# A change to a kernel

A Trainium2 kernel in raw Bass. Each change is traced through the code before it is run; then its result is given, and at the end why.

## The inputs

The reference program's inputs, by name, type and shape:

~~~text
L0_attn_a_x: float32 [8, 256, 256]
L0_attn_a_q_a_w: float32 [192, 256]
L0_attn_a_q_b_w: float32 [2048, 192]
L0_attn_a_kv_a_w: float32 [128, 256]
L0_attn_a_kv_b_w: float32 [3072, 64]
L0_attn_a_o_w: float32 [256, 2048]
L0_attn_b_wq: float32 [256, 16, 128]
L0_attn_b_wk: float32 [256, 16, 128]
L0_attn_b_wv: float32 [256, 16, 128]
L0_attn_b_wo: float32 [16, 128, 256]
L0_ffn_Wg: float32 [8, 256, 256]
L0_ffn_Wu: float32 [8, 256, 256]
L0_ffn_Wd: float32 [8, 256, 256]
L0_ffn_Wr: float32 [256, 8]
L0_ffn_temperature: float32 [1]
~~~

## The kernel

This version passes the check below. Parts that the changes do not touch are left out, as marked.

~~~python
from contextlib import ExitStack
import concourse.bass as bass
from concourse import mybir
import numpy as np
ALU = mybir.AluOpType
ACT = mybir.ActivationFunctionType
# ... lines 7 to 13 stand in the diff
NT = N // P
KD = D // P
G = 512
NG = N // G
TG = G // P
BG = G // T
H = 16
HP = H // 2
QR, KVR, ROT, NOPE, VD = 192, 64, 64, 64, 128
E, F = 8, 256
EPS = 1e-5
GOLDEN_CENTER = 1.0 / np.e
GOLDEN_LOWER = 0.5 - np.log(4.0 / 3.0)
LOGIT_LOWER = float(np.log(GOLDEN_LOWER / (1.0 - GOLDEN_LOWER)))
# ... lines 28 to 34 stand in the diff
    pass
def norm_signals(nc, ctx, c, name):
    sem = lambda n: ctx.enter_context(nc.semaphore(f"{name}_{n}"))
    v = Core()
    v.moments, v.meanvar, v.shifted, v.rstd, v.normed = c.moments, c.meanvar, c.shifted, c.rstd, c.normed
    v.stats_done, v.var_done, v.rstd_done = sem("stats_done"), sem("var_done"), sem("rstd_done")
    v.normed_done, v.turned, v.hi_done, v.lo_done = sem("normed_done"), sem("turned"), sem("hi_done"), sem("lo_done")
    return v
def norm_stats(nc, c, v, dve, s):
    for i in range(TG):
        nc.vector.bn_stats(v.moments[:, i, :], c.x[:, s * TG + i, :]).then_inc(v.stats_done, 1)
    dve.wait_ge(v.stats_done, (2 * s + 1) * TG)
    for i in range(TG):
        nc.vector.bn_aggr(v.meanvar[:, s % 2, i, :], v.moments[:, i, :]).then_inc(v.stats_done, 1)
    dve.wait_ge(v.stats_done, (2 * s + 2) * TG)
    nc.vector.tensor_scalar(v.shifted[:, s % 2], v.meanvar[:, s % 2, :, 1], EPS, None, ALU.add).then_inc(v.var_done, 1)
def norm_rstd(nc, c, v, pool, s):
    pool.wait_ge(v.var_done, s + 1)
    nc.gpsimd.tensor_tensor(v.rstd[:, s % 2], v.shifted[:, s % 2], c.minus_half[:], ALU.pow).then_inc(v.rstd_done, 1)
def norm_rows(nc, c, v, dve, s):
    dve.wait_ge(v.rstd_done, s + 1)
    after(dve, v.turned, KD * s)
    for i in range(TG):
        ins = nc.vector.tensor_scalar(v.normed[:, i, :], c.x[:, s * TG + i, :], v.meanvar[:, s % 2, i, 0:1], v.rstd[:, s % 2, i:i + 1], ALU.subtract, ALU.mult)
# ... lines 59 to 80 left out
def opening(nc, c, name, a, x, const, small, temperature, order, weights, stage, stage_in):
    with ExitStack() as ctx:
        sem = lambda n: ctx.enter_context(nc.semaphore(f"{name}_{n}"))
        sb = lambda n, s, d=F32: ctx.enter_context(nc.sbuf_tensor(f"{name}_{n}", s, d))
        small_in = sb("small_in", [P, KD, S_COLS])
        swapped = sb("swapped", [P, 2, G])
# ... lines 87 to 91 left out
        rope_read, swap_done, sin_done, rotated = sem("rope_read"), sem("swap_done"), sem("sin_done"), sem("rotated")
        keys_hi, keys_lo, turned, values_done = sem("keys_hi"), sem("keys_lo"), sem("turned"), sem("values_done")
        fold_ready, fold_hi = sem("fold_ready"), sem("fold_hi")
        norm, norm_banks = norm_signals(nc, ctx, c, "norm1"), [c.ps[:, 0, :], c.ps[:, 1, :]]
# ... lines 96 to 101 left out
        def _(sp):
            tiles = lambda s: slice(s * TG, (s + 1) * TG)
            rows = x.rearrange("(t p) d -> p t d", p=P)
# ... lines 105 to 114 left out
        def _(pe):
# ... lines 116 to 119 left out
            def project(s, parts):
                pe.wait_ge(norm.lo_done, KD * (s + 1))
                if s == 0:
                    pe.wait_ge(small_lo, 1)
                for m, out, read, count, ready in ((0, Q1, q1_lo, s, q1_ready), (1, Q2, q2_lo, s, q2_ready), (2, KEYS(s), swap_done, s - 1, keys_ready))[parts]:
                    after(pe, read, count)
                    col = slice(m * P, (m + 1) * P)
                    for k in range(KD):
                        ins = matmul3(nc, out, (c.sh[:, k, col], c.sl[:, k, col]), (c.xh[:, k, slot(s)], c.xl[:, k, slot(s)]), k == 0, k == KD - 1)
                    ins.then_inc(ready, 1)
# ... lines 130 to 151 left out
        def _(act):
            def split_small():
# ... lines 154 to 156 left out
                nc.scalar.copy(c.wr[:, :, 0:E], small_in[:, :, S_WR:S_WR + E]).then_inc(small_hi, 1)
            def queries(s):
                act.wait_ge(q1_ready, s + 1)
                nc.scalar.copy(a.q1h[:, slot(s)], Q1).then_inc(q1_hi, 1)
                act.wait_ge(q2_ready, s + 1)
                nc.scalar.copy(a.q2[:, slot(s)], Q2).then_inc(q2_hi, 1)
                act.wait_ge(rope_read, s + 1)
                after(act, rotated, s - 1)
                swap_a(nc, KEYS(s), swapped[:, s % 2, :]).then_inc(swap_done, 1)
            def keys_values(s):
                act.wait_ge(rotated, s + 1)
                nc.scalar.copy(a.kh[:, slot(s)], a.keys[:, slot(s)]).then_inc(keys_hi, 1)
                act.wait_ge(turned, s + 1)
                nc.scalar.copy(a.values[:, s * TG:(s + 1) * TG, :], TURNED(s).rearrange("p (t d) -> p t d", d=KVR)).then_inc(values_done, 1)
# ... lines 171 to 175 left out
                queries(s)
                if s >= 1:
                    keys_values(s - 1)
            for h, bank in ((0, Q1), (1, Q2)):
# ... lines 180 to 187 stand in the diff
                dve.wait_ge(x_in[s], 16)
                norm_stats(nc, c, norm, dve, s)
            def split_small():
                dve.wait_ge(small_hi, 1)
                nc.vector.tensor_tensor(c.sl[:], small_in[:, :, 0:S_WR], c.sh[:].bitcast(F32), ALU.subtract)
                nc.vector.tensor_tensor(c.wr[:, :, E:2 * E], small_in[:, :, S_WR:S_WR + E], c.wr[:, :, 0:E].bitcast(F32), ALU.subtract).then_inc(small_lo, 1)
            def queries(s):
                dve.wait_ge(q1_hi, s + 1)
                nc.vector.tensor_tensor(a.q1l[:, slot(s)], Q1, a.q1h[:, slot(s)].bitcast(F32), ALU.subtract).then_inc(q1_lo, 1)
                dve.wait_ge(q2_hi, s + 1)
                nc.vector.tensor_tensor(a.q2[64:128, slot(s)], Q2[64:128], a.q2[64:128, slot(s)].bitcast(F32), ALU.subtract).then_inc(q2_lo, 1)
                dve.wait_ge(keys_ready, s + 1)
                times_table(nc.vector, c, a.keys[:, slot(s)], KEYS(s), ALL_ROWS, C_COSA).then_inc(rope_read, 1)
# ... lines 201 to 224 left out
        def _(pool):
            def rotate(s):
                pool.wait_ge(swap_done, s + 1)
                after(pool, keys_lo, s - 1)
                rows = swapped[64:128, s % 2, :]
# ... lines 230 to 250 left out
        ins = nc.tensor.matmul(bank[:, m * KVR:(m + 1) * KVR], stage[r, A_PASS + m * P:A_PASS + (m + 1) * P], stage[r, A_K:A_K + KVR], start=True, stop=True)
# ... lines 252 to 257 left out
        ins = nc.scalar.copy(upper, source)
# ... lines 259 to 261 left out
        ins = nc.vector.tensor_tensor(lower, source, upper.bitcast(F32), ALU.subtract)
# ... lines 263 to 266 left out
ALL_ROWS, ROT_ROWS = slice(0, P), slice(64, P)
# ... lines 268 to 271 left out
def swap_a(nc, src, swapped):
    nc.scalar.copy(swapped[64:96], src[96:128])
    return nc.scalar.copy(swapped[96:128], src[64:96])
# ... lines 275 to 277 left out
def times_table(engine, c, out, src, rows, col):
    return engine.tensor_tensor(by_batch(out), by_batch(src), table(c, rows, col), ALU.mult)
def after(engine, semaphore, count):
    if not isinstance(count, int) or count > 0:
        engine.wait_ge(semaphore, count)
PAIRS = 4
def moved(it, s, j, by):
    at = PAIRS * s + j + by
    return it + at // (PAIRS * NG), at // PAIRS % NG, at % PAIRS
def attention_a(nc, c, name, a, weights, stage, stage_in, norm, ahead):
    with ExitStack() as ctx:
        sem = lambda n: ctx.enter_context(nc.semaphore(f"{name}_{n}"))
        sb = lambda n, s, d=F32: ctx.enter_context(nc.sbuf_tensor(f"{name}_{n}", s, d))
        wh, wl = a.wh, a.wl
        woh, wol = sb("woh", [P, D], F32R), sb("wol", [P, D], F32R)
        raw = sb("raw", [P, 2, G])
        qh, ql = sb("qh", [P, 2, 2, G], F32R), sb("ql", [P, 2, 2, G], F32R)
        swapped = sb("swapped", [P, 2, G])
        negmax, total, inv = sb("negmax", [P, PAIRS, 2]), sb("total", [P, 2, TG, 2]), sb("inv", [P, TG, 2])
        probs = sb("probs", [P, PAIRS, 2, T])
        probsT = sb("probsT", [P, PAIRS, 2, T])
        wide, spread, mixed = sb("wide", [P, TG, 2, KVR]), sb("spread", [P, G]), sb("mixed", [P, G])
        mh, ml = sb("mh", [P, 2, G], F32R), sb("ml", [P, 2, G], F32R)
# ... lines 301 to 309 stand in the diff
        MIX = c.ps[:, 5, :]
        OUT = c.ps[:, 7, :]
        folded_out = OUT[:, 0:D]
        LAST = (HP - 1, NG - 1, PAIRS - 1)
        slot_no = lambda it, s: it * NG + s
        pair_no = lambda it, s, j: (it * NG + s) * PAIRS + j
        turn_no = lambda it, s, j: (it * NG + s) * (PAIRS + 1) + j
        batch_head = lambda j: (j // 2, j % 2)
        norm_banks = [PROJ(0), PROJ(1)]
        block = ctx.enter_context(nc.Block())
# ... lines 320 to 338 stand in the diff
            def project(it, s, h):
# ... lines 340 to 346 stand in the diff
                nc.tensor.matmul(out, wh[:, 0, h, :], a.q1l[:, g], start=False, stop=False)
                nc.tensor.matmul(out, wl[:, 1, h, :], a.q2[:, g], start=False, stop=False)
                nc.tensor.matmul(out, wh[:, 1, h, :], a.q2[:, g], start=False, stop=False)
                nc.tensor.matmul(out, wh[:, 0, h, :], a.q1h[:, g], start=False, stop=True).then_inc(proj_ready, 1)
            def scores(it, s, j):
                g = pair_no(it, s, j)
                b, h = batch_head(j)
                if b == 0:
                    pe.wait_ge(q_lo, 2 * slot_no(it, s) + h + 1)
                after(pe, exp_done, g - 1)
                keys = slice(s * G + b * T, s * G + (b + 1) * T)
                for q in range(2):
                    rows = slice(b * T + q * P, b * T + (q + 1) * P)
                    ins = matmul3(nc, S(j)[:, q * T:(q + 1) * T], (qh[:, s % 2, h, rows], ql[:, s % 2, h, rows]), (a.kh[:, keys], a.kl[:, keys]), True, True)
                ins.then_inc(scores_ready, 1)
            def turn(it, s, j):
                u = turn_no(it, s, j)
                pe.wait_ge(exp_done, pair_no(it, s, j) + 1)
# ... lines 365 to 369 left out
                ins.then_inc(turned, 1)
            def turn_inverse(it, s):
                n = slot_no(it, s)
                pe.wait_ge(wide_done, n + 1)
                after(pe, taken, turn_no(it, s, PAIRS) - 1)
                out = TURN(s + PAIRS)
                for t in range(TG):
                    ins = nc.tensor.transpose(out[:, t * P:(t + 1) * P], wide[:, t].rearrange("p h d -> p (h d)"), c.ident)
                ins.then_inc(turned, 1)
            def mix(it, s):
                n = slot_no(it, s)
                pe.wait_ge(taken, turn_no(it, s, PAIRS - 1) + 1)
# ... lines 382 to 387 left out
            def output(it, s, i, bank=OUT):
                n = slot_no(it, s)
                if i == 0:
                    pe.wait_ge(mix_lo, n + 1)
                    if s == 0:
                        pe.wait_ge(wo_lo, it + 1)
                if bank is OUT:
                    after(pe, out_added, 2 * n + i)
                else:
                    pe.wait_ge(exp_done, PAIRS * NG * HP)
                for t in range(2):
                    tok = slice((2 * i + t) * P, (2 * i + t + 1) * P)
                    ins = matmul3(nc, bank[:, t * D:(t + 1) * D], (mh[:, s % 2, tok], ml[:, s % 2, tok]), (woh[:], wol[:]), True, True)
# ... lines 401 to 427 stand in the diff
                    for j in range(PAIRS):
                        step(it, s, j)
            project(0, 0, 0)
            project(0, 0, 1)
            project(0, 1, 0)
            project(0, 1, 1)
            scores(0, 0, 0)
# ... lines 435 to 442 left out
            output(HP - 1, NG - 1, 1, S(1))
            norm_turn(nc, c, norm, pe, 2, norm_banks)
        @block.scalar
        def _(act):
            def fold_query(it, h):
                act.wait_ge(fold_ready, 2 * it + h - 1)
                fold_upper(nc, PROJ(h), stage, wh, h).then_inc(fold_hi, 1)
# ... lines 450 to 460 stand in the diff
                if not (isinstance(n, int) and n == 0):
                    act.wait_ge(turned, turn_no(it, s, j) - PAIRS)
                after(act, inv_done, n - 1)
                for q in range(2):
                    ins = nc.scalar.activation(probs[:, j, q, :], S(j)[:, q * T:(q + 1) * T], ACT.Exp, bias=negmax[:, j, q:q + 1], accum_out=total[:, s % 2, 2 * b + q, h:h + 1])
                ins.then_inc(exp_done, 1)
            def take_turned(it, s, j):
                act.wait_ge(turned, turn_no(it, s, j) + 1)
                after(act, pv_done, slot_no(it, s))
                nc.scalar.copy(probsT[:, j].rearrange("p k t -> p (k t)"), TURN(s + j)).then_inc(taken, 1)
            def take_inverse(it, s):
                act.wait_ge(turned, turn_no(it, s, PAIRS) + 1)
                after(act, mixed_done, slot_no(it, s))
                nc.scalar.copy(spread[:], TURN(s + PAIRS)).then_inc(taken, 1)
            def mixed_hi(it, s):
                n = slot_no(it, s)
                act.wait_ge(mixed_done, n + 1)
                after(act, out_ready, 2 * (n - 1))
                nc.scalar.copy(mh[:, s % 2, :], mixed[:]).then_inc(mix_hi, 1)
# ... lines 480 to 508 stand in the diff
            with act.Fori(1, HP - 1) as it:
                head_pair(it)
            head_pair(HP - 1)
            mixed_hi(HP - 1, NG - 1)
# ... lines 513 to 515 left out
        def _(dve):
            def fold_query(it, h):
                dve.wait_ge(fold_hi, 2 * it + h - 1)
                fold_lower(nc, PROJ(h), stage, wh, wl, h).then_inc(fold_lo, 1)
            def fold_output(it):
                dve.wait_ge(wo_hi, it + 1)
                nc.vector.tensor_tensor(wol[:], folded_out, woh[:].bitcast(F32), ALU.subtract).then_inc(wo_lo, 1)
            def rope(it, s, h):
# ... lines 524 to 573 stand in the diff
                    normalise_stats(s - 2)
                if last and s >= 2 and j == 3:
                    norm_rows(nc, c, norm, dve, s - 2)
                if last and s == 3 and j == 1:
                    norm_lo(nc, c, norm, dve, 0, norm_banks)
            def normalise_stats(s):
                dve.wait_ge(out_added, 2 * slot_no(HP - 1, s) + 2)
                norm_stats(nc, c, norm, dve, s)
            def head_pair(it):
# ... lines 583 to 591 stand in the diff
            with dve.Fori(1, HP - 1) as it:
                head_pair(it)
# ... lines 594 to 600 stand in the diff
            add_out(HP - 1, NG - 1, 0, S(0))
            add_out(HP - 1, NG - 1, 1, S(1))
            normalise_stats(NG - 1)
# ... lines 604 to 626 stand in the diff
    with ExitStack() as ctx:
        sem = lambda n: ctx.enter_context(nc.semaphore(f"{name}_{n}"))
        sb = lambda n, s, d=F32: ctx.enter_context(nc.sbuf_tensor(f"{name}_{n}", s, d))
        wh, wl = sb("wh", [P, 3, KD, 2 * P], F32R), sb("wl", [P, 3, KD, 2 * P], F32R)
        woh, wol = sb("woh", [P, 2, D], F32R), sb("wol", [P, 2, D], F32R)
        qk = sb("qk", [P, 2, 4, G])
        swapped = sb("swapped", [P, 2, G])
        values = sb("values", [P, 2, TG, 2 * P])
        negmax, total, inv = (sb(n, [P, PAIRS, 2]) for n in ("negmax", "total", "inv"))
        probs, probsT = sb("probs", [P, PAIRS, W]), sb("probsT", [P, 2, W])
        mh, ml = sb("mh", [P, 2, 2, G], F32R), sb("ml", [P, 2, 2, G], F32R)
        w_hi, w_lo, wo_hi, wo_lo = sem("w_hi"), sem("w_lo"), sem("wo_hi"), sem("wo_lo")
        proj_ready, rope_read, rotated, values_done = sem("proj_ready"), sem("rope_read"), sem("rotated"), sem("values_done")
        scores_ready, maxed, exp_done, inv_done, scaled = sem("scores_ready"), sem("maxed"), sem("exp_done"), sem("inv_done"), sem("scaled")
        turned, probsT_done, pv_done, mix_hi, mix_lo = sem("turned"), sem("probsT_done"), sem("pv_done"), sem("mix_hi"), sem("mix_lo")
        vproj_ready, out_ready, out_added = sem("vproj_ready"), sem("out_ready"), sem("out_added")
        swap_done, sin_done = sem("swap_done"), sem("sin_done")
        S = lambda j: c.ps[:, j % 2, :]
        TURN = c.ps[:, 2, 0:W]
        PROJ = lambda i: c.ps[:, 3 + i % 2, :]
        MIX = lambda h: c.ps[:, 5 + h, :]
        OUT = c.ps[:, 7, :]
        span = [slice(0, P), slice(P, W)]
# ... lines 650 to 652 left out
        slot_no = lambda it, s: it * NG + s
        pair_no = lambda it, s, j: (it * NG + s) * PAIRS + j
# ... lines 655 to 658 left out
        def _(sp):
            fetch(sp, ahead)
            with sp.Fori(1, HP) as it:
# ... lines 662 to 664 left out
                sp.dma_start(wo_stage[:], w_out[bass.ds(it, 1)].squeeze(0)).then_inc(wo_in, 16)
        @block.tensor
        def _(pe):
            def project(it, s, i):
                n = slot_no(it, s)
                if i == 0 and s == 0:
                    pe.wait_ge(w_lo, 2 * it + 1)
                if i >= 2:
                    pe.wait_ge(rope_read, 4 * n + i - 1)
                    pe.wait_ge(swap_done, 4 * n + i - 1)
                else:
                    after(pe, values_done, 2 * n + i - 1)
                col = slice((i // 2) * P, (i // 2) * P + P)
                g = slice(s * G, (s + 1) * G)
                for k in range(KD):
                    ins = matmul3(nc, PROJ(i), (wh[:, i % 2, k, col], wl[:, i % 2, k, col]), (c.xh[:, k, g], c.xl[:, k, g]), k == 0, k == KD - 1)
                ins.then_inc(proj_ready, 1)
            def project_values(it, s, i):
# ... lines 683 to 685 left out
                pe.wait_ge(rope_read, 4 * n + 3 + i)
                pe.wait_ge(swap_done, 4 * n + 3 + i)
                for t in range(2):
                    tok = slice(s * G + (2 * i + t) * P, s * G + (2 * i + t + 1) * P)
                    for k in range(KD):
                        ins = matmul3(nc, PROJ(i)[:, t * 2 * P:(t + 1) * 2 * P], (c.xh[:, k, tok], c.xl[:, k, tok]), (wh[:, 2, k, :], wl[:, 2, k, :]), k == 0, k == KD - 1)
                ins.then_inc(vproj_ready, 1)
            def scores(it, s, j):
                g = pair_no(it, s, j)
# ... lines 695 to 705 stand in the diff
                pe.wait_ge(scaled, g + 1)
                after(pe, probsT_done, g)
                for i in range(3):
                    ins = nc.tensor.transpose(TURN[:, i * P:(i + 1) * P], probs[:, j, i * P:(i + 1) * P], c.ident)
                ins.then_inc(turned, 1)
            def mix(it, s, j):
                n, g = slot_no(it, s), pair_no(it, s, j)
# ... lines 713 to 721 left out
                nc.tensor.matmul(out[:, P:T], v(1), probsT[:, j % 2, T:W], start=False, stop=True).then_inc(pv_done, 1)
            def output(it, s, i, bank=OUT):
                n = slot_no(it, s)
                if i == 0:
                    pe.wait_ge(mix_lo, 2 * n + 2)
# ... lines 727 to 730 left out
                else:
                    pe.wait_ge(exp_done, PAIRS * NG * HP)
# ... lines 733 to 737 left out
            def step(it, s, j):
                first, last = it == 0 if isinstance(it, int) else False, it == HP - 1 if isinstance(it, int) else False
# ... lines 740 to 744 left out
                nxt = moved(it, s, 0, PAIRS)[:2]
# ... lines 746 to 758 left out
            def head_pair(it):
                for s in range(NG):
                    for j in range(PAIRS):
                        step(it, s, j)
# ... lines 763 to 786 left out
        def _(act):
            def split_hi(it, part):
                act.wait_ge(stage_in, 16 * (it + 1))
# ... lines 790 to 793 left out
                nc.scalar.copy(flat(wh[:, parts[part]]), flat(stage[:, parts[part]])).then_inc(w_hi, 1)
            def split_wo(it):
                act.wait_ge(wo_in, 16 * (it + 1))
                after(act, out_ready, 2 * NG * it)
                nc.scalar.copy(woh[:], wo_stage[:]).then_inc(wo_hi, 1)
            def swap(it, s, i):
                m = 4 * slot_no(it, s) + i
                act.wait_ge(rope_read, m + 1)
                after(act, rotated, m - 1)
                swap_b(nc, PROJ(i), swapped[:, i % 2, :]).then_inc(swap_done, 1)
# ... lines 804 to 812 stand in the diff
                act.wait_ge(turned, g + 1)
                after(act, pv_done, g - 1)
                nc.scalar.copy(probsT[:, j % 2, :], TURN).then_inc(probsT_done, 1)
            def take_values(it, s, i):
                n = slot_no(it, s)
                act.wait_ge(vproj_ready, 2 * n + i + 1)
                after(act, pv_done, PAIRS * (n - 1))
                nc.scalar.copy(values[:, s % 2, 2 * i:2 * i + 2, :], PROJ(i).rearrange("p (t d) -> p t d", t=2)).then_inc(values_done, 1)
            def mixed_hi(it, s, h):
                n = slot_no(it, s)
                act.wait_ge(pv_done, PAIRS * n + 2 * h + 2)
                after(act, out_ready, 2 * (n - 1))
                nc.scalar.copy(mh[:, s % 2, h, :], MIX(h)).then_inc(mix_hi, 1)
            def step(it, s, j):
                first, last = it == 0 if isinstance(it, int) else False, it == HP - 1 if isinstance(it, int) else False
# ... lines 828 to 848 left out
            def head_pair(it):
                for s in range(NG):
                    for j in range(PAIRS):
                        step(it, s, j)
# ... lines 853 to 874 left out
        def _(dve):
            def split_lo(it, part):
                dve.wait_ge(w_hi, 2 * it + part + 1)
                nc.vector.tensor_tensor(flat(wl[:, parts[part]]), flat(stage[:, parts[part]]), flat(wh[:, parts[part]]).bitcast(F32), ALU.subtract).then_inc(w_lo, 1)
            def split_wo(it):
                dve.wait_ge(wo_hi, it + 1)
                nc.vector.tensor_tensor(wol[:], wo_stage[:], woh[:].bitcast(F32), ALU.subtract).then_inc(wo_lo, 1)
            def rope(it, s, i):
                m = 4 * slot_no(it, s) + i
# ... lines 884 to 892 stand in the diff
                dve.wait_ge(exp_done, g + 1)
                nc.vector.reciprocal(inv[:, j, :], total[:, j, :]).then_inc(inv_done, 1)
                dve.wait_ge(inv_done, g + 1)
                for q in range(2):
                    ins = nc.vector.tensor_scalar(probs[:, j, span[q]], probs[:, j, span[q]], inv[:, j, q:q + 1], None, ALU.mult)
                ins.then_inc(scaled, 1)
            def mixed_lo(it, s, h):
                n = slot_no(it, s)
                dve.wait_ge(mix_hi, 2 * n + h + 1)
                nc.vector.tensor_tensor(ml[:, s % 2, h, :], MIX(h), mh[:, s % 2, h, :].bitcast(F32), ALU.subtract).then_inc(mix_lo, 1)
            def add_out(it, s, i, bank=OUT):
                dve.wait_ge(out_ready, 2 * slot_no(it, s) + i + 1)
                t = s * TG + 2 * i
                nc.vector.tensor_tensor(c.x[:, t:t + 2, :], bank.rearrange("p (t d) -> p t d", d=D), c.x[:, t:t + 2, :], ALU.add).then_inc(out_added, 1)
            def step(it, s, j):
                first, last = it == 0 if isinstance(it, int) else False, it == HP - 1 if isinstance(it, int) else False
# ... lines 909 to 939 left out
            def normalise_stats(s):
                dve.wait_ge(out_added, 2 * slot_no(HP - 1, s) + 2)
                norm_stats(nc, c, norm, dve, s)
            def head_pair(it):
                for s in range(NG):
                    for j in range(PAIRS):
                        step(it, s, j)
# ... lines 947 to 951 left out
            for i in range(4):
                rope(0, 0, i)
            norm_lo(nc, c, own_norm, dve, 2, own_banks)
            norm_rows(nc, c, own_norm, dve, 3)
            norm_lo(nc, c, own_norm, dve, 3, own_banks)
            rope(0, 1, 0)
            rope(0, 1, 1)
# ... lines 959 to 968 stand in the diff
            norm_lo(nc, c, norm, dve, 1, norm_banks)
            norm_rows(nc, c, norm, dve, NG - 2)
            add_out(HP - 1, NG - 1, 0, S(0))
            add_out(HP - 1, NG - 1, 1, S(1))
# ... lines 973 to 975 left out
        def _(pool):
            norm_rstd(nc, c, own_norm, pool, 2)
            norm_rstd(nc, c, own_norm, pool, 3)
            pool.wait_ge(own_norm.rstd_done, NG)
            with pool.Fori(0, HP) as it:
                for s in range(NG):
                    for i in range(4):
                        m = 4 * (it * NG + s) + i
                        pool.wait_ge(swap_done, m + 1)
                        rows, other = qk[:, s % 2, i, :], swapped[:, i % 2, :]
                        times_table(nc.gpsimd, c, other, other, ALL_ROWS, C_SINB).then_inc(sin_done, 1)
                        pool.wait_ge(sin_done, m + 1)
                        pool.wait_ge(rope_read, m + 1)
                        nc.gpsimd.tensor_tensor(rows, rows, other, ALU.add).then_inc(rotated, 1)
            for s in range(NG):
                norm_rstd(nc, c, norm, pool, s)
def experts(nc, c, name, weights, stage, stage_in, own_norm, ahead=(), norm=None, result=None):
    with ExitStack() as ctx:
        sem = lambda n: ctx.enter_context(nc.semaphore(f"{name}_{n}"))
        sb = lambda n, s, d=F32: ctx.enter_context(nc.sbuf_tensor(f"{name}_{n}", s, d))
# ... lines 996 to 1009 left out
        out_ready, out_added, stored = sem("out_ready"), sem("out_added"), sem("stored")
        GATE = lambda m: c.ps[:, 2 * m, :]
        UP = lambda m: c.ps[:, 2 * m + 1, :]
        OUT = lambda i: c.ps[:, 4 + i, :].rearrange("p (t d) -> p t d", d=D)
# ... lines 1014 to 1040 left out
        def _(pe):
# ... lines 1042 to 1083 left out
            def turn(it, first, last):
                for e in range(2):
                    for s in range(NG):
                        nxt = (it, e, s + 1) if s + 1 < NG else (it, 1, 0) if e == 0 else (it + 1, 0, 0)
# ... lines 1088 to 1150 left out
        def _(dve):
# ... lines 1152 to 1214 left out
            def add_out(it, e, s):
                n = 8 * it + 4 * e + s
                if s == 0:
                    dve.wait_ge(col_done, 2 * it + e + 1)
                for i in range(2):
                    dve.wait_ge(out_ready, 2 * n + i + 1)
                    for t in range(2):
                        at = s * TG + 2 * i + t
                        ins = nc.vector.scalar_tensor_tensor(out=c.x[:, at, :], in0=OUT(i)[:, t, :], scalar=col[:, e, at:at + 1], in1=c.x[:, at, :], op0=ALU.mult, op1=ALU.add)
                    ins.then_inc(out_added, 1)
# ... lines 1225 to 1264 left out
def hybrid_kernel(nc, x, const, order, small, temperature, wa, wb_qkv, wb_out, wf, out):
    with ExitStack() as ctx:
        sb = lambda n, s, d=F32: ctx.enter_context(nc.sbuf_tensor(n, s, d))
        c = Core()
        c.x = sb("x", [P, NT, D])
# ... lines 1270 to 1276 stand in the diff
        c.wr = sb("wr", [P, KD, P], F32R)
        c.minus_half = sb("minus_half", [P, TG])
        a_stage = sb("a_stage", [P, A_COLS])
        b_stage = sb("b_stage", [P, 3, KD, 2 * P])
# ... lines 1281 to 1284 left out
        stored = [ctx.enter_context(nc.semaphore(f"stored_{s}")) for s in range(NG)]
# ... lines 1286 to 1289 left out
        c.ps = ctx.enter_context(nc.psum_tensor("ps", [P, 8, 512], F32))
# ... lines 1291 to 1302 left out
def constants():
    const = np.zeros((P, C_COLS), np.float32)
# ... lines 1305 to 1313 left out
    freqs = np.power(np.float32(10000.0), -np.arange(half, dtype=np.float32) / half).astype(np.float32)
    rad = (pos[None, :] * freqs[:, None]).astype(np.float32)
    mult = np.float32((1.0 / 128.0) ** 0.5)
    for r in (0, 64):
        const[r:r + 64, C_COSB:C_COSB + T] = np.cos(rad) * mult
# ... lines 1319 to 1325 stand in the diff
    import numpy as _np
    import concourse.bacc as _bacc
    from concourse import mybir as _mybir
    from concourse.bass_utils import run_bass_kernel_spmd as _run
    w = {k: _np.asarray(v) for k, v in inputs.items()}
    const, order = constants()
# ... lines 1332 to 1364 left out
~~~

## The check

Each version is built for the chip and then run in the instruction-level simulator with its race detector on. The run must end, and the outputs must be finite and agree with the reference within bounds. A version can fail by a data race, a semaphore race, a deadlock, NaN or inf, wrong values, a read of memory that it has not written, or a refusal by the build. The simulator fills memory that was never written with NaN and refuses most reads of bytes that still belong to an earlier tile.

## Change 1, to the kernel above

~~~diff
--- before.py
+++ after.py
@@ -7,7 +7,6 @@
 AX = mybir.AxisListType.X
 F32 = mybir.dt.float32
 F32R = mybir.dt.float32r
-BF16 = mybir.dt.bfloat16
 P = 128
 B, T, D = 8, 256, 256
 N = B * T
@@ -28,7 +27,7 @@
 A_PASS, A_K, A_ROT, A_V, A_O = 0, 256, 320, 576, 704
 A_COLS = 1216
 C_COSA, C_SINA, C_COSB, C_SINB, C_IDENT, C_MASK = 0, 256, 512, 768, 1024, 1152
-C_COLS = 1280
+C_COLS = 1408
 S_QA, S_KVA, S_WR = 0, 256, 384
 S_COLS = 392
 class Core:
@@ -180,8 +179,6 @@
                 act.wait_ge(fold_ready, h + 1)
                 fold_upper(nc, bank, stage, a.wh, h).then_inc(fold_hi, 1)
             keys_values(NG - 1)
-            nc.scalar.copy(c.ident16[:], c.const[:, C_IDENT:C_IDENT + P])
-            nc.scalar.copy(c.mask16[:], c.const[:, C_MASK:C_MASK + P])
         @block.vector
         def _(dve):
             def stats(s):
@@ -301,9 +298,10 @@
         fold_ready, fold_hi, fold_lo = sem("fold_ready"), sem("fold_hi"), sem("fold_lo")
         wo_ready, wo_hi, wo_lo = sem("wo_ready"), sem("wo_hi"), sem("wo_lo")
         proj_ready, rope_read, rotated, q_hi, q_lo = sem("proj_ready"), sem("rope_read"), sem("rotated"), sem("q_hi"), sem("q_lo")
+        outputs_in = sem("outputs_in")
         scores_ready, maxed, exp_done, inv_done, wide_done, mixed_done = sem("scores_ready"), sem("maxed"), sem("exp_done"), sem("inv_done"), sem("wide_done"), sem("mixed_done")
         turned, taken, pv_done, mix_hi, mix_lo = sem("turned"), sem("taken"), sem("pv_done"), sem("mix_hi"), sem("mix_lo")
-        out_ready, out_added, swap_done, sin_done = sem("out_ready"), sem("out_added"), sem("swap_done"), sem("sin_done")
+        out_ready, out_added = sem("out_ready"), sem("out_added")
         S = lambda j: c.ps[:, j % 2, :]
         TURN = lambda u: c.ps[:, 2 + 4 * (u % 2), :]
         PROJ = lambda h: c.ps[:, 3 + h, :]
@@ -320,19 +318,24 @@
         @block.sync
         def _(sp):
             fetch(sp, ahead)
-            with sp.Fori(1, HP) as it:
+            sp.dma_start(stage[:, 0:A_V], weights[1][:, 0:A_V]).then_inc(stage_in, 16)
+            sp.wait_ge(wo_ready, 1)
+            sp.dma_start(stage[:, A_V:], weights[1][:, A_V:]).then_inc(outputs_in, 16)
+            with sp.Fori(2, HP) as it:
+                sp.wait_ge(fold_lo, 2 * it - 2)
+                sp.dma_start(stage[:, 0:A_V], weights[bass.ds(it, 1)].squeeze(0)[:, 0:A_V]).then_inc(stage_in, 16)
                 sp.wait_ge(wo_ready, it)
-                sp.dma_start(stage[:], weights[bass.ds(it, 1)].squeeze(0)).then_inc(stage_in, 16)
+                sp.dma_start(stage[:, A_V:], weights[bass.ds(it, 1)].squeeze(0)[:, A_V:]).then_inc(outputs_in, 16)
         @block.tensor
         def _(pe):
             def fold_query(it, h):
                 if h == 0:
                     pe.wait_ge(stage_in, 16 * (it + 1))
                 after(pe, rope_read, 2 * NG * it + h - 1)
-                after(pe, swap_done, 2 * NG * it + h - 1)
                 fold_product(nc, PROJ(h), stage, h).then_inc(fold_ready, 1)
             def fold_output(it):
                 after(pe, out_added, 2 * NG * it)
+                after(pe, outputs_in, 16 * it)
                 for h in range(2):
                     ins = nc.tensor.matmul(folded_out[64 * h:64 * h + 64], stage[:, A_V + h * KVR:A_V + (h + 1) * KVR], stage[:, A_O + h * D:A_O + (h + 1) * D], start=True, stop=True)
                 ins.then_inc(wo_ready, 1)
@@ -340,7 +343,6 @@
                 if s == 0:
                     after(pe, fold_lo, 2 * it + h - 1)
                 after(pe, rope_read, 2 * slot_no(it, s) + h - 1)
-                after(pe, swap_done, 2 * slot_no(it, s) + h - 1)
                 g = slice(s * G, (s + 1) * G)
                 out = PROJ(h)
                 nc.tensor.matmul(out, wl[:, 0, h, :], a.q1h[:, g], start=True, stop=False)
@@ -401,27 +403,27 @@
                 ins.then_inc(out_ready, 1)
             def step(it, s, j):
                 first, last = it == 0 if isinstance(it, int) else False, it == HP - 1 if isinstance(it, int) else False
-                if not (last and s == NG - 1 and j >= 2):
+                ahead = not (last and s == NG - 1 and j >= 2)
+                if ahead and j < PAIRS - 1:
                     scores(*moved(it, s, j, 2))
                 turn(it, s, j)
-                if j == PAIRS - 1:
-                    turn_inverse(it, s)
+                if ahead and j == PAIRS - 1:
+                    scores(*moved(it, s, j, 2))
+                if j in (0, 1) and not (last and s >= NG - 2):
+                    project(*moved(it, s, 0, 2 * PAIRS)[:2], j)
                 if j == 0 and not (first and s <= 1):
                     output(*moved(it, s, 0, -2 * PAIRS)[:2], 1)
                 if j == 2 and not (first and s == 0):
                     output(*moved(it, s, 0, -PAIRS)[:2], 0)
-                if j in (1, 3) and not (last and s >= NG - 2):
-                    project(*moved(it, s, 0, 2 * PAIRS)[:2], j // 2)
-                if s == 1 and j == 3 and not last:
-                    fold_query(it + 1, 0)
-                if s == 2 and j == 1 and not last:
-                    fold_query(it + 1, 1)
+                if s == 1 and j >= 2 and not last:
+                    fold_query(it + 1, j - 2)
                 if s == 1 and j == 1:
                     fold_output(it)
                 if j == PAIRS - 1:
                     mix(it, s)
+                    turn_inverse(it, s)
                 if last and s == 3 and j == 0:
-                    pe.wait_ge(swap_done, 2 * NG * HP)
+                    pe.wait_ge(rope_read, 2 * NG * HP)
                     norm_turn(nc, c, norm, pe, 0, norm_banks)
             def head_pair(it):
                 for s in range(NG):
@@ -450,11 +452,6 @@
             def fold_output(it):
                 act.wait_ge(wo_ready, it + 1)
                 nc.scalar.copy(woh[:], folded_out).then_inc(wo_hi, 1)
-            def swap(it, s, h):
-                m = 2 * slot_no(it, s) + h
-                act.wait_ge(rope_read, m + 1)
-                after(act, rotated, m - 1)
-                swap_a(nc, PROJ(h), swapped[:, h, :]).then_inc(swap_done, 1)
             def exps(it, s, j):
                 n, (b, h) = slot_no(it, s), batch_head(j)
                 act.wait_ge(maxed, pair_no(it, s, j) + 1)
@@ -480,29 +477,24 @@
             def step(it, s, j):
                 first, last = it == 0 if isinstance(it, int) else False, it == HP - 1 if isinstance(it, int) else False
                 take_turned(it, s, j)
-                if s == 2 and j in (0, 2) and not last:
-                    fold_query(it + 1, j // 2)
-                if j == 1 and not (first and s == 0):
-                    mixed_hi(*moved(it, s, 0, -PAIRS)[:2])
                 if not (last and s == NG - 1 and j >= 2):
                     exps(*moved(it, s, j, 2))
+                if j == 0 and not (first and s == 0):
+                    mixed_hi(*moved(it, s, 0, -PAIRS)[:2])
                 if j == PAIRS - 1:
                     take_inverse(it, s)
-                if j == 0 and not (last and s == NG - 1):
-                    swap(*moved(it, s, 0, PAIRS)[:2], 1)
+                if s == 1 and j == 3 and not last:
+                    fold_query(it + 1, 0)
+                if s == 2 and j == 0 and not last:
+                    fold_query(it + 1, 1)
                 if last and s == 3 and j == 0:
                     norm_hi(nc, c, norm, act, 0, norm_banks)
                 if j == 1 and s == 1:
                     fold_output(it)
-                if j == 2 and not (last and s >= NG - 2):
-                    swap(*moved(it, s, 0, 2 * PAIRS)[:2], 0)
             def head_pair(it):
                 for s in range(NG):
                     for j in range(PAIRS):
                         step(it, s, j)
-            swap(0, 0, 0)
-            swap(0, 0, 1)
-            swap(0, 1, 0)
             exps(0, 0, 0)
             exps(0, 0, 1)
             head_pair(0)
@@ -524,50 +516,54 @@
                 m = 2 * slot_no(it, s) + h
                 dve.wait_ge(proj_ready, m + 1)
                 after(dve, q_lo, m - 1)
-                times_table(nc.vector, c, raw[:, h, :], PROJ(h), ALL_ROWS, C_COSA).then_inc(rope_read, 1)
+                after(dve, rotated, m - 1)
+                times_table(nc.vector, c, raw[:, h, :], PROJ(h), ALL_ROWS, C_COSA)
+            def rope_sines(it, s, h):
+                times_table(nc.vector, c, swapped[64:96, h, :], PROJ(h)[96:128], slice(96, 128), C_SINA)
+                times_table(nc.vector, c, swapped[96:128, h, :], PROJ(h)[64:96], slice(64, 96), C_SINA).then_inc(rope_read, 1)
             def row_max(it, s, j):
                 dve.wait_ge(scores_ready, pair_no(it, s, j) + 1)
                 nc.vector.tensor_reduce(negmax[:, j, :], S(j).rearrange("p (q t) -> p q t", q=2), AX, ALU.max, negate=True).then_inc(maxed, 1)
             def invert(it, s):
                 n = slot_no(it, s)
                 dve.wait_ge(exp_done, PAIRS * (n + 1))
+                after(dve, wide_done, n)
                 nc.vector.reciprocal(inv[:], total[:, s % 2]).then_inc(inv_done, 1)
-                dve.wait_ge(inv_done, n + 1)
-                after(dve, turned, turn_no(it, s, 0))
-                nc.vector.tensor_copy(wide[:], inv[:].unsqueeze(3).to_broadcast([P, TG, 2, KVR])).then_inc(wide_done, 1)
             def normalise(it, s):
                 n = slot_no(it, s)
                 dve.wait_ge(pv_done, n + 1)
                 dve.wait_ge(taken, turn_no(it, s, PAIRS) + 1)
+                after(dve, mix_lo, n)
                 nc.vector.tensor_tensor(mixed[:], MIX, spread[:], ALU.mult).then_inc(mixed_done, 1)
-            def mixed_lo(it, s):
-                n = slot_no(it, s)
-                dve.wait_ge(mix_hi, n + 1)
-                nc.vector.tensor_tensor(ml[:, s % 2, :], mixed[:], mh[:, s % 2, :].bitcast(F32), ALU.subtract).then_inc(mix_lo, 1)
             def add_out(it, s, i, bank=OUT):
                 dve.wait_ge(out_ready, 2 * slot_no(it, s) + i + 1)
                 t = s * TG + 2 * i
                 nc.vector.tensor_tensor(c.x[:, t:t + 2, :], bank.rearrange("p (t d) -> p t d", d=D), c.x[:, t:t + 2, :], ALU.add).then_inc(out_added, 1)
             def step(it, s, j):
                 first, last = it == 0 if isinstance(it, int) else False, it == HP - 1 if isinstance(it, int) else False
-                if j == 1 and not (first and s <= 1):
-                    add_out(*moved(it, s, 0, -2 * PAIRS)[:2], 1)
                 if not (last and s == NG - 1 and j >= 2):
                     row_max(*moved(it, s, j, 2))
                 if j == 0 and not (first and s == 0):
                     normalise(*moved(it, s, 0, -PAIRS)[:2])
+                if j == 1 and not (first and s <= 1):
+                    add_out(*moved(it, s, 0, -2 * PAIRS)[:2], 1)
+                if j == 3 and not (first and s == 0):
+                    add_out(*moved(it, s, 0, -PAIRS)[:2], 0)
                 if j == 2:
                     invert(it, s)
-                if s == 2 and j in (0, 2) and not last:
-                    fold_query(it + 1, j // 2)
-                if j == 0 and not (last and s == NG - 1):
-                    rope(*moved(it, s, 0, PAIRS)[:2], 1)
-                if j == 2 and not (last and s >= NG - 2):
-                    rope(*moved(it, s, 0, 2 * PAIRS)[:2], 0)
-                if j == 3 and not (first and s == 0):
-                    add_out(*moved(it, s, 0, -PAIRS)[:2], 0)
-                if j == 1 and not (first and s == 0):
-                    mixed_lo(*moved(it, s, 0, -PAIRS)[:2])
+                if not (last and s >= NG - 2):
+                    nxt = moved(it, s, 0, 2 * PAIRS)[:2]
+                    if j == 0:
+                        rope(*nxt, 0)
+                        rope_sines(*nxt, 0)
+                    if j == 1:
+                        rope(*nxt, 1)
+                    if j == 2:
+                        rope_sines(*nxt, 1)
+                if s == 1 and j == 3 and not last:
+                    fold_query(it + 1, 0)
+                if s == 2 and j == 0 and not last:
+                    fold_query(it + 1, 1)
                 if s == 1 and j == 1:
                     fold_output(it)
                 if last and s >= 2 and j == 2:
@@ -583,9 +579,10 @@
                 for s in range(NG):
                     for j in range(PAIRS):
                         step(it, s, j)
-            rope(0, 0, 0)
-            rope(0, 0, 1)
-            rope(0, 1, 0)
+            for s in range(2):
+                for h in range(2):
+                    rope(0, s, h)
+                    rope_sines(0, s, h)
             row_max(0, 0, 0)
             row_max(0, 0, 1)
             head_pair(0)
@@ -594,7 +591,6 @@
             head_pair(HP - 1)
             normalise(HP - 1, NG - 1)
             add_out(HP - 1, NG - 2, 1)
-            mixed_lo(HP - 1, NG - 1)
             normalise_stats(NG - 2)
             norm_lo(nc, c, norm, dve, 1, norm_banks)
             norm_rows(nc, c, norm, dve, NG - 2)
@@ -604,23 +600,41 @@
             norm_lo(nc, c, norm, dve, NG - 2, norm_banks)
         @block.gpsimd
         def _(pool):
-            def finish_queries(n, s, h):
-                pool.wait_ge(swap_done, 2 * n + h + 1)
+            def finish_queries(n, h):
+                pool.wait_ge(rope_read, 2 * n + h + 1)
                 rows, other = raw[64:128, h, :], swapped[64:128, h, :]
-                times_table(nc.gpsimd, c, other, other, ROT_ROWS, C_SINA).then_inc(sin_done, 1)
-                pool.wait_ge(sin_done, 2 * n + h + 1)
-                pool.wait_ge(rope_read, 2 * n + h + 1)
-                nc.gpsimd.tensor_tensor(rows, rows, other, ALU.add).then_inc(rotated, 1)
+                nc.gpsimd.tensor_tensor(rows, rows, other, ALU.subtract).then_inc(rotated, 1)
                 pool.wait_ge(rotated, 2 * n + h + 1)
                 after(pool, scores_ready, PAIRS * (n - 2) + h + 3)
-                nc.gpsimd.tensor_copy(qh[:, s % 2, h, :], raw[:, h, :]).then_inc(q_hi, 1)
+                nc.gpsimd.tensor_copy(qh[:, n % 2, h, :], raw[:, h, :]).then_inc(q_hi, 1)
                 pool.wait_ge(q_hi, 2 * n + h + 1)
-                nc.gpsimd.tensor_tensor(ql[:, s % 2, h, :], raw[:, h, :], qh[:, s % 2, h, :].bitcast(F32), ALU.subtract).then_inc(q_lo, 1)
+                nc.gpsimd.tensor_tensor(ql[:, n % 2, h, :], raw[:, h, :], qh[:, n % 2, h, :].bitcast(F32), ALU.subtract).then_inc(q_lo, 1)
                 pool.wait_ge(q_lo, 2 * n + h + 1)
+            def widen(n):
+                pool.wait_ge(inv_done, n + 1)
+                after(pool, turned, (PAIRS + 1) * n)
+                nc.gpsimd.tensor_copy(wide[:], inv[:].unsqueeze(3).to_broadcast([P, TG, 2, KVR])).then_inc(wide_done, 1)
+                pool.wait_ge(wide_done, n + 1)
+            def mixed_lo(n):
+                pool.wait_ge(mix_hi, n + 1)
+                nc.gpsimd.tensor_tensor(ml[:, n % 2, :], mixed[:], mh[:, n % 2, :].bitcast(F32), ALU.subtract).then_inc(mix_lo, 1)
+                pool.wait_ge(mix_lo, n + 1)
+            for n in range(2):
+                for h in range(2):
+                    finish_queries(n, h)
             for n in range(HP * NG):
-                for h in range(2):
-                    finish_queries(n, n % NG, h)
-            for s in range(NG):
+                if n >= 1:
+                    mixed_lo(n - 1)
+                if n + 2 < HP * NG:
+                    finish_queries(n + 2, 0)
+                widen(n)
+                if n + 2 < HP * NG:
+                    finish_queries(n + 2, 1)
+                else:
+                    norm_rstd(nc, c, norm, pool, n + 2 - HP * NG)
+                    pool.wait_ge(norm.rstd_done, n + 3 - HP * NG)
+            mixed_lo(HP * NG - 1)
+            for s in range(2, NG):
                 norm_rstd(nc, c, norm, pool, s)
 def attention_b(nc, c, name, w_qkv, w_out, stage, wo_stage, stage_in, wo_in, own_norm, norm, ahead):
     W = T + P
@@ -695,11 +709,9 @@
                 h, b = j // 2, j % 2
                 if b == 0:
                     pe.wait_ge(rotated, 4 * slot_no(it, s) + 2 * h + 2)
-                after(pe, exp_done, g - 1)
+                after(pe, maxed, g - 1)
                 for q in range(2):
-                    out = S(j)[:, span[q]]
-                    nc.tensor.matmul(out, qk[:, s % 2, 2 * h, b * T + q * P:b * T + (q + 1) * P], qk[:, s % 2, 2 * h + 1, b * T:b * T + (q + 1) * P], start=True, stop=False)
-                    ins = nc.tensor.matmul(out[:, q * P:(q + 1) * P], c.ident16[:], c.mask16[:], start=False, stop=True)
+                    ins = nc.tensor.matmul(S(j)[:, span[q]], qk[:, s % 2, 2 * h, b * T + q * P:b * T + (q + 1) * P], qk[:, s % 2, 2 * h + 1, b * T:b * T + (q + 1) * P], start=True, stop=True)
                 ins.then_inc(scores_ready, 1)
             def turn(it, s, j):
                 g = pair_no(it, s, j)
@@ -804,9 +816,8 @@
             def exps(it, s, j):
                 g = pair_no(it, s, j)
                 act.wait_ge(maxed, g + 1)
-                after(act, turned, g - PAIRS + 1)
                 for q in range(2):
-                    ins = nc.scalar.activation(probs[:, j, span[q]], S(j)[:, span[q]], ACT.Exp, bias=negmax[:, j, q:q + 1], accum_out=total[:, j, q:q + 1])
+                    ins = nc.scalar.activation(probs[:, j, span[q]], probs[:, j, span[q]], ACT.Exp, scale=-1.0, bias=negmax[:, j, q:q + 1], accum_out=total[:, j, q:q + 1])
                 ins.then_inc(exp_done, 1)
             def take_turned(it, s, j):
                 g = pair_no(it, s, j)
@@ -884,9 +895,12 @@
                 dve.wait_ge(proj_ready, m + 1)
                 times_table(nc.vector, c, qk[:, s % 2, i, :], PROJ(i), ALL_ROWS, C_COSB).then_inc(rope_read, 1)
             def row_max(it, s, j):
-                dve.wait_ge(scores_ready, pair_no(it, s, j) + 1)
+                g = pair_no(it, s, j)
+                after(dve, turned, g - PAIRS + 1)
+                dve.wait_ge(scores_ready, g + 1)
                 for q in range(2):
-                    ins = nc.vector.tensor_reduce(negmax[:, j, q:q + 1], S(j)[:, span[q]], AX, ALU.max, negate=True)
+                    mask = c.const[:, C_MASK + (1 - q) * P:C_MASK + 2 * P]
+                    ins = nc.vector.tensor_tensor_reduce(out=probs[:, j, span[q]], in0=S(j)[:, span[q]], in1=mask, scale=-1.0, scalar=3e38, op0=ALU.add, op1=ALU.min, accum_out=negmax[:, j, q:q + 1])
                 ins.then_inc(maxed, 1)
             def scale(it, s, j):
                 g = pair_no(it, s, j)
@@ -959,10 +973,8 @@
             row_max(0, 0, 0)
             row_max(0, 0, 1)
             scale(0, 0, 0)
-            head_pair(0)
-            with dve.Fori(1, HP - 1) as it:
+            for it in range(HP):
                 head_pair(it)
-            head_pair(HP - 1)
             mixed_lo(HP - 1, NG - 1, 1)
             add_out(HP - 1, NG - 2, 1)
             normalise_stats(NG - 2)
@@ -1270,7 +1282,6 @@
         c.xh, c.xl = sb("xh", [P, KD, N], F32R), sb("xl", [P, KD, N], F32R)
         c.const = sb("const", [P, C_COLS])
         c.ident = c.const[:, C_IDENT:C_IDENT + P]
-        c.ident16, c.mask16 = sb("ident16", [P, P], BF16), sb("mask16", [P, P], BF16)
         c.order = sb("order", [P, E])
         c.temperature, c.inv_temperature = sb("temperature", [P, 1]), sb("inv_temperature", [P, 1])
         c.sh, c.sl = sb("sh", [P, KD, S_WR], F32R), sb("sl", [P, KD, S_WR], F32R)
@@ -1319,7 +1330,7 @@
     const[0:64, C_SINB:C_SINB + T] = -np.sin(rad) * mult
     const[64:128, C_SINB:C_SINB + T] = np.sin(rad) * mult
     const[:, C_IDENT:C_IDENT + P] = np.eye(P, dtype=np.float32)
-    const[:, C_MASK:C_MASK + P] = np.triu(np.full((P, P), -1e30, np.float32), 1)
+    const[:, C_MASK + P:C_MASK + 2 * P] = np.triu(np.full((P, P), -1e30, np.float32), 1)
     order = np.arange(E, 0, -1, dtype=np.float32).reshape(1, E)
     return const, order
 def kernel(**inputs):
~~~

### Trace

1. Hunks in order.
 - BF16 goes; C_COLS 1280→1408; `ident16`, `mask16` and their ScalarE copies go.
 - Attention A: new `outputs_in`; `swap_done`, `sin_done` go.
 - Sync: stage load split at A_V=576, with waits on `fold_lo` and `wo_ready`.
 - PE: swap waits go; `project`, `fold_query` and `turn_inverse` change places in `step`.
 - ScalarE: `swap` goes; folds and `mixed_hi` move.
 - VectorE: `rope_sines` writes `swapped` from PROJ (banks 3, 4); `invert` loses the widening; `mixed_lo` leaves.
 - Pool: subtract, `widen`, `mixed_lo`, early `norm_rstd`.
 - Attention B: mask matmul goes; `scores` waits on `maxed`; `row_max` becomes `tensor_tensor_reduce` into `probs`; exp runs in place; VectorE loop unrolled.
 - Constants: mask at C_MASK+P.

2. Can the first unguarded load, `sp.dma_start(stage[:, 0:A_V], weights[1]...)`, overwrite head pair 0? Its query fold is done in `opening`. `project(0, 0, 0)` already reads `wh` from there with no wait (`after(pe, fold_lo, -1)`), so the phases are separated. `fold_output(0)` reads only columns from A_V on, and that load waits for `wo_ready` 1. At it=2, `fold_lo` >= 2 means both folds of it=1 are finished; `wo_ready` >= 2 means fold_output(1) is finished. At it=7 the values are 12 and 7, matching.

3. Can two DMAs fill one count? The `stage_in` load for it=2 is issued after `fold_lo` 2, hence after PE passed 32. The `outputs_in` load for it=2 follows `wo_ready` 2, hence PE passed `outputs_in` 16. No two loads on one semaphore are in flight together, so the shared-semaphore hazard stated in the Trainium skill's "DMA: Bandwidth & Descriptors" does not arise.

4. PROJ reuse. Projection m=2n+h waits `rope_read` >= m-1, the reader of m-2. `rope_read` now comes from the second sine product, after the cosine product and first sine product on the same strict-FIFO engine. For m=2 it waits 1; for m=63 it waits 62. The fold of it=1, h=0 waits `rope_read` 7 (projection 6 read); h=1 waits 8. project(1,0,0) waits `fold_lo` 1, project(1,0,1) waits 2. Every user of banks 3 and 4 is ordered. `norm_turn` waits 64, all of them.

5. Is the sign right? Formerly row 64 held src[96] times sin[64], then added. Now it holds src[96] times sin[96], then is subtracted. That agrees if the sine table has opposite signs in its two halves; the C_SINB lines show this layout, but the C_SINA lines are left out. Both inputs start at partition 96, one PSUM and one SBUF, with output at 64; each piece is 32 partitions. The skill's hang condition needs two SBUF inputs, so it is not met.

6. `raw` and `swapped`. rope m waits `q_lo` >= m-1 and `rotated` >= m-1, the last readers of m-2. Prologue m=2 needs 1 and 1, supplied by pool's finish_queries(0,0), which needs `rope_read` 1. No cycle. Pool's overwrite of `qh[:, n % 2, h]` waits 4(n-2)+h+3. For n=2, h=0 that is 3, pair 2, the last use of head 0 in slot 0. For n=31, h=1 it is 120, pair 119. Correct.

7. Does pool's fixed order deadlock? Trip n needs, in turn:
 - `mix_hi` n, from ScalarE step (n,0) after VectorE `normalise(n-1)` at (n,0).
 - `rope_read` 2n+5, from VectorE (n,0), and `scores_ready` 4n+3, from PE (n,0).
 - `inv_done` n+1, from VectorE (n,2), and `turned` 5n.
 - `rope_read` 2n+6, from VectorE (n,2), and `scores_ready` 4n+4.
 Other engines ask back: PE (n,2) output wants `mix_lo` n, the first item; turn_inverse(n) at (n,3) wants `wide_done` n+1; scores(n+1,0) at (n,2) wants `q_lo` 2n+3, from trip n-1. VectorE rope(n+2,1) at (n,1) wants `q_lo` 2n+4, also trip n-1. Each request points backwards.

8. Buffers of `widen` and `mixed_lo`. `wide` was read by turn_inverse(n-1), turn number 5n-1, so `turned` 5n fits. `inv` waits `wide_done` n. `mixed` waits `mix_lo` n, which itself follows `mix_hi` n. `ml[n%2]` follows `mix_hi` n+1, which followed `out_ready` 2(n-1). Operands are all SBUF, legal for GpSimd, and each pool result read next is waited for.

9. The fold at (s=1, j=3) on ScalarE stands behind `take_inverse`; does that loop? `take_inverse` wants PE turn_inverse, behind fold_query h=1 on PE, which wants `rope_read` 8it+8 from VectorE (1,2). VectorE's own fold wait is at (1,3), later. PE fold_query needs the stage load already permitted by step 2. fold_output at (1,1) waits `out_added` 8it, from VectorE add_out at (1,1). That add_out stands before the rope, whose projection PE issued before fold_output. Closed.

10. Moved turn_inverse. Turn order remains 0,1,2,3,inverse, and banks 2/6 still alternate; `taken` >= u-1 covers u-2. mix wants `taken` of turn 3 only, from the head of ScalarE's step. It no longer waits behind the inverse.

11. Tail. Trip 30 runs `norm_rstd` 0, wanting `var_done` 1 from normalise_stats(0) at VectorE (2,2), after invert(30). norm_rows(0) at (2,3) then gets `rstd_done` 1. Trip 31 does s=1, from (3,2). mixed_lo(31) precedes `norm_rstd` 2, and `mix_hi` 32 needs only normalise(31), which VectorE issues before normalise_stats(2). No cycle.

12. Attention B values. q=0 has 128 columns and mask C_MASK+P..C_MASK+2P; q=1 has 256 and mask C_MASK..C_MASK+2P, zeros then triangle. 1152+256=1408 fits. With result -(S+mask) and minimum seeded 3e38, `negmax` is minus the maximum; exp(-1·out+negmax) gives exp(S+mask-max), and masked elements become exp(-1e30)=0. The whole row is written before being read. One input is PSUM, which VectorE permits. How `scale` and `scalar` enter `tensor_tensor_reduce` the Trainium skill does not say; the arguments fit this reading. Whoever loads `const` is in left-out lines; its array takes C_COLS.

13. Attention B order. S bank g%2: `maxed` >= g-1 covers pair g-2, and exp no longer reads PSUM. The final `output` into S waits all `exp_done`. `probs[:, j]`: `turned` >= g-3 covers pair g-4; g=4 waits 1. ScalarE's dropped wait is covered through `maxed`. Could the new VectorE wait close a cycle? row_max(k+2) wants turn(k-1), which wants `scaled` k and probsT of pair k-2, both from earlier VectorE and ScalarE work. The step bodies are left out, so exact placement is not visible; `scale(0, 0, 0)` in the prologue places scaling one pair ahead, leaving slack. Unrolling alters no count, since the step logic already takes integers.

14. Space: const grows 512 B per partition; the two bf16 [128,128] buffers free 512 B. Even.

15. No fault is established. The riskiest new access is the `probs` write by `row_max`, closed by `after(dve, turned, g - PAIRS + 1)`. Residual risk lies in the reduction's semantics, the C_SINA signs, and hidden step order in attention B. The forecast is a pass.

Verdict before the run: it passes the check (chance of passing: 77 in 100).

### Result

The version passed the check. It also gave the right result on a Trainium2 chip.

## Why change 1 passed

A near version failed with a data race:

~~~text
RaceCondition: Serialization hazard (Pool instruction with Q7 core 4 reading SBUF partitions 64-79 then Pool instruction with Q7 core 0 reading SBUF partitions 64-79): the earlier instruction is Pool instruction #23 and engine Pool is only synchronized with Pool instructions through #22 when the current instruction issues; two Q7 cores both reading, or both writing, the same 16 SBUF partitions at the same time can corrupt data and hang the Pool engine (seen on trn2 hardware). Make the Pool engine wait for the earlier instruction's completion before it issues the current one.
Earlier instruction:
[cut]
~~~

From that version to this one:

~~~diff
--- before.py
+++ after.py
@@ -604,5 +604,5 @@
                 pool.wait_ge(rope_read, 2 * n + h + 1)
                 rows, other = raw[64:128, h, :], swapped[64:128, h, :]
-                nc.gpsimd.tensor_tensor(rows, rows, other, ALU.add).then_inc(rotated, 1)
+                nc.gpsimd.tensor_tensor(rows, rows, other, ALU.subtract).then_inc(rotated, 1)
                 pool.wait_ge(rotated, 2 * n + h + 1)
                 after(pool, scores_ready, PAIRS * (n - 2) + h + 3)
@@ -610,11 +610,14 @@
                 pool.wait_ge(q_hi, 2 * n + h + 1)
                 nc.gpsimd.tensor_tensor(ql[:, n % 2, h, :], raw[:, h, :], qh[:, n % 2, h, :].bitcast(F32), ALU.subtract).then_inc(q_lo, 1)
+                pool.wait_ge(q_lo, 2 * n + h + 1)
             def widen(n):
                 pool.wait_ge(inv_done, n + 1)
                 after(pool, turned, (PAIRS + 1) * n)
                 nc.gpsimd.tensor_copy(wide[:], inv[:].unsqueeze(3).to_broadcast([P, TG, 2, KVR])).then_inc(wide_done, 1)
+                pool.wait_ge(wide_done, n + 1)
             def mixed_lo(n):
                 pool.wait_ge(mix_hi, n + 1)
                 nc.gpsimd.tensor_tensor(ml[:, n % 2, :], mixed[:], mh[:, n % 2, :].bitcast(F32), ALU.subtract).then_inc(mix_lo, 1)
+                pool.wait_ge(mix_lo, n + 1)
             for n in range(2):
                 for h in range(2):
@@ -630,4 +633,5 @@
                 else:
                     norm_rstd(nc, c, norm, pool, n + 2 - HP * NG)
+                    pool.wait_ge(norm.rstd_done, n + 3 - HP * NG)
             mixed_lo(HP * NG - 1)
             for s in range(2, NG):
~~~

The easiest place to break was the mix of operand starts on Pool. The rotation uses `raw[64:128, h, :]`, so core 0 touches partitions 64-79. The `ql` subtraction, `widen` and `mixed_lo` start at partition 0, so core 4 touches them. The message states the rule: two Q7 cores may not read, or write, the same 16 partitions at once. The GPSIMD reference agrees that consecutive Pool instructions are no barrier between cores.

Three waits close each meeting in which the instruction from partition 0 comes first: `pool.wait_ge(q_lo, 2 * n + h + 1)`, `pool.wait_ge(wide_done, n + 1)` and `pool.wait_ge(mix_lo, n + 1)`. The other order, a rotation and then the `qh` copy, is closed by the wait on `rotated`, which stands in both versions. The near version lacked all three and failed with core 4, then core 0, on partitions 64-79. The message does not name the lines. The likely pair is a `ql` subtraction and the next rotation: `rope_read` 2 shows nothing about `q_lo` 1. The diff also turns `ALU.add` into `ALU.subtract`, which changes values and no access, and adds a wait on `norm.rstd_done`, after which no rotation follows; neither bears on this race. Each wait left out alone is not run.

In the passing kernel the `q_lo` wait already stood, and the widening and `mixed_lo` ran on VectorE. The change moved both to Pool, beside the rotations, and added their waits.

The trace in hindsight. The forecast was right, but no step closed the hazard of differing start partitions. Step 8 tested buffer reuse and that "each pool result read next is waited for"; `wide` and `ml` are not read next on Pool, yet in the printed code only their waits put `widen` and `mixed_lo` before the next rotation. One sentence of step 13 is false: "row_max(k+2) wants turn(k-1), which wants `scaled` k and probsT of pair k-2". `turned` >= k-1 means pair k-2 is turned, which wants `scaled` k-1 and probsT of pair k-3. Step 5 rested on the left-out C_SINA lines, step 12 on an assumed meaning of the reduction and the left-out load of `const`, step 13 on hidden step bodies; the passing run settles these doubts.

To carry over. When work moves onto Pool beside instructions whose operands start at another partition, map the Q7 cores from each operand's start and look for a wait on the earlier instruction's completion, even where neither reads the other's result.
